# A change to a kernel

A Trainium2 kernel in Tile for eight cores. Each change is traced through the code before it is run; then its result is given, and at the end why.

## The inputs

From the reference program:

~~~python
kernel_name = 'mk_adj_preln_d4_adj_r2_ef943c'
~~~

The reference program's inputs, by name, type and shape, before any split over the cores:

~~~text
x: bfloat16 [8192, 64]
adj: bfloat16 [8192, 8192]
L0_gnn_u: bfloat16 [8192, 64]
L1_gnn_W: bfloat16 [128, 64]
L1_gnn_b: bfloat16 [64]
L2_gnn_W: bfloat16 [64, 64]
L3_gnn_W: bfloat16 [64, 128]
~~~

## The kernel

This version passes the check below.

~~~python
import concourse.tile as tile
from concourse import mybir
from concourse.masks import make_identity
F32 = mybir.dt.float32
BF16 = mybir.dt.bfloat16
ACT = mybir.ActivationFunctionType
ALU = mybir.AluOpType
NP = 4
LN_EPS = 1e-5
L2_EPS = 1e-12
KEEP_T = 0.1
GATHER = "R (g c) f -> S (R c) g f"
TINY = 1e-30
def input_shard_spec():
    rows = ("core_a", "core_b", "hbm")
    return {"x": (rows, None), "adj": (rows, None), "L0_gnn_u": (rows, None)}
def kernel(tc: tile.TileContext, ins: dict, outs: list) -> None:
    nc = tc.nc
    x_d, adj_d, u_d = ins["x"], ins["adj"], ins["L0_gnn_u"]
    w1_d, b1_d, w2_d, w3_d = ins["L1_gnn_W"], ins["L1_gnn_b"], ins["L2_gnn_W"], ins["L3_gnn_W"]
    out_d = outs[0]
    from contextlib import ExitStack
    with ExitStack() as st:
        cst = st.enter_context(tc.sbuf_pool(name="cst", bufs=1))
        big = st.enter_context(tc.sbuf_pool(name="big", bufs=1))
        wk = st.enter_context(tc.sbuf_pool(name="wk", bufs=2))
        st_stage = st.enter_context(ExitStack())
        stage = st_stage.enter_context(tc.sbuf_pool(name="stage", bufs=3))
        ps_t = st.enter_context(tc.psum_pool(name="ps_t", bufs=1))
        ps_y = st.enter_context(tc.psum_pool(name="ps_y", bufs=1))
        ps_z = st.enter_context(tc.psum_pool(name="ps_z", bufs=3))
        E = mybir.EngineType
        st.enter_context(tc.manual_schedule(engines={E.PE, E.DVE, E.Activation, E.SP, E.Pool}))
        xb = cst.tile([128, 2 * NP, 65], BF16, name="xb")
        nc.gpsimd.memset(xb[:, :, 64:65], 1.0)
        T = [big.tile([128, 32, 256], F32, name=f"T{p}") for p in range(NP)]
        Tb = [t[:].bitcast(BF16).rearrange("k w (i e) -> k w i e", e=2) for t in T]
        quad = T[3][0:64, 0:5].bitcast(BF16)
        quads = [quad[:, 2 * k:2 * k + 2].rearrange("q w (p a f) -> q (w p) a f", a=2, f=128) for k in range(2)]
        for dst, src in zip(quads, (x_d, u_d)):
            nc.scalar.dma_start(
                out=dst.rearrange("q p a f -> q p (a f)"), in_=src[:, :].rearrange("(p q r) f -> q p (r f)", p=NP, r=4)
            )
        h0_all = big.tile([128, 8, NP, 2, 65], BF16, name="h0_all")
        hA = [[big.tile([128, 8, 2, 64], BF16, name=f"hA{l}_{p}") for p in range(NP)] for l in range(3)]
        eps = cst.tile([128, 1], F32, name="eps")
        nc.gpsimd.memset(eps[:], LN_EPS)
        warm = cst.tile([128, 1], F32, name="warm")
        nc.scalar.sqrt(warm[:], eps[:])
        id32 = cst.tile([128, 128], F32, name="id32")
        make_identity(nc, id32[:])
        idb = cst.tile([128, 128], BF16, name="idb")
        nc.gpsimd.tensor_copy(idb[:], id32[:])
        sel = quad[:, 4, 0:256].rearrange("q (a o b) -> q a o b", a=2, b=2)
        nc.gpsimd.memset(sel, 0.0)
        for a in range(2):
            nc.gpsimd.tensor_copy(sel[:, a, :, a], id32[0:64, 0:64])
        def spread(k):
            pt = ps_z.tile([128, 2 * NP, 64], F32, name=f"sp{k}", tag="z")
            for a in range(2):
                nc.tensor.matmul(
                    pt[:].rearrange("q m f -> q (m f)"), sel[:, a].rearrange("q o b -> q (o b)"), quads[k][:, :, a, :],
                    start=a == 0, stop=a == 1,
                )
            return pt[:]
        shared = [h0_all[:]] + [t[:] for l in hA for t in l]
        st_cc = st.enter_context(ExitStack())
        cc = st_cc.enter_context(
            tc.collective(replica_groups=[list(range(8))], shared_outs=shared, sems=4 + 3 * NP)
        )
        sem_i = [0]
        def share(dst_tile, dst, src, pat, **sizes):
            s = cc.sems[sem_i[0]]
            sem_i[0] += 1
            inc = cc.remote_dma_broadcast_einops(dst, src, remote_sem=s, repeat=pat, sizes=sizes or None)
            cc.wait_inc(s, inc, acquire=[dst_tile])
        w1b = cst.tile([128, 64], BF16, name="w1b")
        w1a = cst.tile([128, 2, 64], BF16, name="w1a")
        b1 = cst.tile([128, 64], BF16, name="b1")
        nc.gpsimd.memset(w1a[:], 0.0)
        w2s = cst.tile([128, 64], BF16, name="w2s")
        w3n = cst.tile([64, 4, 64], BF16, name="w3n")
        w3 = cst.tile([128, 2, 2, 64], BF16, name="w3")
        nc.gpsimd.memset(w3[:], 0.0)
        def load_weights():
            dma = nc.sync.dma_start
            for hlf in range(2):
                dma(out=w1a[64 * hlf:64 * hlf + 64, hlf, :], in_=w1_d[0:64, :])
            dma(out=b1[:], in_=b1_d[None, :].broadcast_to([128, 64]))
            for dst, src in ((w1b, w1_d[64:128, :]), (w2s, w2_d[:, :])):
                for hlf in range(2):
                    dma(out=dst[64 * hlf:64 * hlf + 64, :], in_=src)
        def load_w3():
            for k in range(2):
                nc.sync.dma_start(
                    out=w3n[:, 2 * k:2 * k + 2, :], in_=w3_d[:, None, 64 * k:64 * k + 64].broadcast_to([64, 2, 64])
                )
        adj_v = adj_d[:, :].rearrange("(p b i s) (k h x) -> p s k h i b x", p=NP, b=4, s=2, k=4, h=2)
        adj_r = adj_d[:, :].rearrange("(p b i s) (k x) -> p s b k i x", p=NP, b=4, s=2, k=4)
        stages = {}
        by_cols = range(8, 14)
        def by_rows(c):
            return stages[c][:].rearrange("q b h x -> q (b h x)").rearrange("q (b h x) -> q b h x", b=2, h=2)
        def load(c):
            p, t, half = c // 4, (c // 2) % 2, c % 2
            sg = stages[c] = stage.tile([128, 4, 2, 256], F32, name="sg")
            if c in by_cols:
                for k in range(4):
                    for h in range(2):
                        nc.sync.dma_start(
                            out=sg[32 * k:32 * k + 32, :, h, :].bitcast(BF16),
                            in_=adj_v[p, t, k, h, :, :, 512 * half:512 * half + 512],
                        )
                return
            if c == 15:
                for x in range(2):
                    for b in range(2):
                        for h in range(2):
                            cols = slice(1024 * h + 512 * x, 1024 * h + 512 * x + 512)
                            nc.sync.dma_start(out=sg[:, 2 * x + b, h].bitcast(BF16), in_=adj_r[p, t, 2 + b, :, :, cols])
                return
            for b in range(2):
                nc.sync.dma_start(
                    out=by_rows(c)[:, b].bitcast(BF16).rearrange("q h x -> q (h x)"), in_=adj_r[p, t, 2 * half + b]
                )
        def tr(c, bb):
            p, t, half = c // 4, (c // 2) % 2, c % 2
            if c in by_cols:
                for b in (2 * bb, 2 * bb + 1):
                    i0 = 128 * t + 32 * b
                    src = stages[c][:, b].rearrange("q h (w c) -> q w h c", w=16)
                    nc.vector.transpose(T[p][:, 16 * half:16 * half + 16, i0:i0 + 32], src)
                return
            i0 = 128 * t + 32 * (2 * half + bb)
            if c == 15:
                for b, k, n in [(0, 0, 16)] + [(1, k, 4) for k in range(0, 16, 4)]:
                    src = stages[c][:, 2 * bb + b].rearrange("q h (w c) -> q w h c", w=16)
                    i0 = 128 * t + 64 + 32 * b
                    nc.vector.transpose(T[p][:, 16 * bb + k:16 * bb + k + n, i0:i0 + 32], src[:, k:k + n])
                return
            src = by_rows(c)[:, bb].rearrange("q h (w c) -> q w h c", w=32)
            nc.vector.transpose(T[p][:, :, i0:i0 + 32], src)
        def ln_stats(xs, n):
            bs = wk.tile([128, n, 6], F32, name=f"bs{n}")
            mv = wk.tile([128, n, 2], F32, name=f"mv{n}")
            for k in range(n):
                nc.vector.bn_stats(bs[:, k, :], xs[:, k, :])
            for k in range(n):
                nc.vector.bn_aggr(mv[:, k, :], bs[:, k, :])
            return mv
        def ln_sd(mv, n):
            sd = wk.tile([128, n], F32, name=f"sd{n}")
            nc.scalar.activation(sd[:], mv[:, :, 1], ACT.Sqrt, bias=eps[:, 0:1])
            return sd
        def ln_center(xs, mv, n):
            xm = wk.tile([128, n, 64], F32, name=f"xm{n}")
            nc.vector.tensor_tensor(xm[:], xs, mv[:, :, 0:1].broadcast_to([128, n, 64]), op=ALU.subtract)
            return xm
        def ln_scale(dst, xm, sd, n, scale=None):
            rs = wk.tile([128, n, 1], F32, name=f"rs{n}")
            nc.vector.reciprocal(rs[:, :, 0], sd[:])
            if scale is not None:
                nc.vector.tensor_tensor(rs[:, :, 0], rs[:, :, 0], scale, op=ALU.mult)
            nc.vector.scalar_tensor_tensor(dst, xm[:], 0.0, rs[:].broadcast_to([128, n, 64]), op0=ALU.max, op1=ALU.mult)
        keep = cst.tile([128, 8, 64], F32, name="keep")
        h0 = cst.tile([128, 8, 65], BF16, name="h0")
        nc.gpsimd.memset(h0[:, :, 64:65], 1.0)
        xs_all = cst.tile([128, 2 * NP, 65], F32, name="xs_all")
        xs = [xs_all[:, 2 * p:2 * p + 2, 0:64] for p in range(NP)]
        for c in range(3):
            load(c)
        xb8, ub8 = spread(0), spread(1)
        mv = ln_stats(xb8, 8)
        sd = ln_sd(mv, 8)
        nc.vector.tensor_scalar(keep[:], ub8, KEEP_T, 1.0 / (1.0 - KEEP_T), op0=ALU.is_ge, op1=ALU.mult)
        hx = xs_all[:, :, 0:64]
        nc.vector.tensor_tensor(hx, xb8, mv[:, :, 0:1].broadcast_to([128, 8, 64]), op=ALU.subtract)
        nc.vector.scalar_tensor_tensor(hx, hx, 0.0, keep[:], op0=ALU.max, op1=ALU.mult)
        nc.scalar.copy(xb[:, :, 0:64], xb8)
        rs = cst.tile([128, 8, 1], F32, name="rs0")
        nc.vector.reciprocal(rs[:, :, 0], sd[:])
        nc.vector.tensor_tensor(h0[:, :, 0:64], hx, rs[:].broadcast_to([128, 8, 64]), op=ALU.mult)
        share(h0_all[:], h0_all[:].rearrange("k g p e f -> k g (p e f)"), h0[:].rearrange("q k f -> q (k f)"), GATHER, g=8)
        degc = [cst.tile([128, 2], F32, name=f"degc{p}") for p in range(NP)]
        d1 = [xs_all[:, 2 * p:2 * p + 2, 64] for p in range(NP)]
        e2 = [cst.tile([128, 2], F32, name=f"e2{p}") for p in range(NP)]
        dinv = [cst.tile([128, 2], F32, name=f"dinv{p}") for p in range(NP)]
        rdeg = [cst.tile([128, 2], F32, name=f"rdeg{p}") for p in range(NP)]
        ho = [[cst.tile([128, 2, 64], BF16, name=f"ho{l}_{p}") for p in range(NP)] for l in range(3)]
        dg = [cst.tile([128, 2, 128], BF16, name=f"dg{p}") for p in range(NP)]
        sbd = [cst.tile([128, 128], BF16, name=f"sbd{p}") for p in range(NP)]
        c3 = [keep[:, 2 * p:2 * p + 2, :] for p in range(NP)]
        yP = {}
        zP = {}
        v = {}
        def share_h(l, p):
            share(hA[l][p][:], hA[l][p][:].rearrange("k g e f -> k g (e f)"), ho[l][p][:].rearrange("q s f -> q (s f)"), GATHER, g=8)
        def share_tile(p, t):
            share(hA[0][p][:, :, t, :], hA[0][p][:, :, t, :], ho[0][p][:, t, :], GATHER, g=8)
        def y_tile(l, p):
            if (l, p) not in yP:
                yP[l, p] = ps_y.tile([128, 256], F32, name=f"y{p}", tag=f"y{p}")
            return yP[l, p]
        started = set()
        def mm_unit(l, jp, ip, last=False, mid=None, half=None, js=None, at=6):
            y = y_tile(l, ip)
            lo, hi = (0, 256) if half is None else (128 * half, 128 * half + 128)
            blocks = [(g, e) for g in range(8) for e in range(2) if js is None or e == js]
            for n, (g, e) in enumerate(blocks):
                if n == at and mid is not None:
                    mid()
                s = n % 2
                first = (l, ip, s) not in started
                started.add((l, ip, s))
                nc.tensor.matmul(
                    y[64 * s:64 * s + 64, lo:hi],
                    hA[l][jp][:, g, e, :],
                    Tb[ip][:, 8 * jp + g, lo:hi, e],
                    start=first,
                    stop=last and n + 2 >= len(blocks),
                    skip_group_check=True,
                )
        def self_unit(l, ip):
            y = y_tile(l, ip)
            for s in range(2):
                assert (l, ip, s) in started
                nc.tensor.matmul(
                    y[64 * s:64 * s + 64, 128 * s:128 * s + 128], ho[l][ip][:, s, :], idb[:],
                    start=False, stop=False, skip_group_check=True,
                )
        def rows_t(dst, src, diag):
            pt = ps_t.tile([128, 128], F32, name="pth", tag="tr")
            for s in range(2):
                nc.tensor.matmul(pt[64 * s:64 * s + 64, :], src[:, s, :], diag[s], start=True, stop=True, skip_group_check=True)
            nc.scalar.copy(dst[:], pt[:])
        wide = [False]
        def col_mm(out, lhsT, rhs, start, stop):
            n = 1 if wide[0] else 2
            for h in range(n):
                part = slice(128 // n * h, 128 // n * (h + 1))
                nc.tensor.matmul(out[part], lhsT[:, part], rhs, start=start, stop=stop, skip_group_check=True)
        def y_copy(l, p):
            ysb = v["ysb", p] = wk.tile([128, 256], BF16, name="ysb")
            y = y_tile(l, p)
            nc.scalar.copy(ysb[:], y[:])
        def z_mm(z, p, w, start):
            for t in range(2):
                col_mm(z[:, t, :], v["ysb", p][:, 128 * t:128 * t + 128], w[:], start and t == 0, True)
        pls = {}
        def l0_mm(p, t, half):
            if half == 0:
                if t == 0 or p >= 2:
                    pls[p, t] = ps_z.tile([128, 2, 65], F32, name="pl", tag="z")
                else:
                    pls[p, t] = pls[p, 0]
                nc.tensor.matmul(
                    pls[p, t][:, t, :], idb[:], xb[:, 2 * p + t, :],
                    start=t == 0 or p >= 2, stop=False, skip_group_check=True,
                )
            pl = pls[p, t]
            for w in range(16 * half, 16 * half + 16):
                jp, g = divmod(w, 8)
                for e in range(2):
                    nc.tensor.matmul(
                        pl[:, t, :],
                        Tb[p][:, w, 128 * t:128 * t + 128, e],
                        h0_all[:, g, jp, e, :],
                        start=False,
                        stop=w == 31 and e == 1,
                        skip_group_check=True,
                    )
        def l0_b(p, t, n):
            k = 2 * p + t
            pl = pls[p, t][:, t:t + n, :]
            v["mv", p, t] = mv = ln_stats(pl[:, :, 0:64], n)
            v["sd", p, t] = ln_sd(mv, n)
            if p < 2:
                nc.scalar.copy(xs_all[:, k:k + n, :], pl)
                xm = v["xm", p, t] = wk.tile([128, n, 64], F32, name=f"xm{n}")
                nc.gpsimd.tensor_tensor(xm[:], xs_all[:, k:k + n, 0:64], mv[:, :, 0:1].broadcast_to([128, n, 64]), op=ALU.subtract)
            else:
                v["xm", p, t] = ln_center(pl[:, :, 0:64], mv, n)
                nc.scalar.copy(xs_all[:, k:k + n, :], pl)
        def l0_s(p, t, n):
            ln_scale(ho[0][p][:, t:t + n, :], v["xm", p, t], v["sd", p, t], n)
            if n == 2:
                share_h(0, p)
            else:
                share_tile(p, t)
        def l0_act(p, t):
            x = xs[p][:, t, :]
            cols = cst.tile([128, 5], F32, name=f"la_{p}{t}")
            sm, nm, sq, sd, rs = [cols[:, k:k + 1] for k in range(5)]
            jk = wk.tile([128, 1, 64], F32, name="xm1")
            nc.scalar.activation(x, pls[p, t][:, t, 0:64], ACT.Identity, accum_out=sm)
            nc.scalar.copy(d1[p][:, t:t + 1], pls[p, t][:, t, 64:65])
            nc.gpsimd.tensor_scalar(nm, sm, -1.0 / 64, None, op0=ALU.mult)
            nc.scalar.activation(jk[:, 0, :], x, ACT.Square, bias=nm, accum_out=sq)
            nc.scalar.activation(sd, sq, ACT.Sqrt, bias=eps[:, 0:1], scale=1.0 / 64)
            nc.scalar.activation(jk[:, 0, :], x, ACT.Relu, bias=nm)
            def finish():
                nc.vector.reciprocal(rs, sd)
                nc.scalar.activation(ho[0][p][:, t, :], jk[:, 0, :], ACT.Copy, scale=rs)
                share_tile(p, t)
            v["finish", p, t] = finish
        sqd = [cst.tile([128, 2], F32, name=f"sqd{p}") for p in range(NP)]
        pos = [cst.tile([128, 2], F32, name=f"pos{p}") for p in range(NP)]
        def l0_c(p):
            g = nc.gpsimd
            g.tensor_scalar(degc[p][:], d1[p], 1.0, None, op0=ALU.max)
            for t in range(2):
                g.tensor_scalar(dg[p][:, t, :], idb[:], degc[p][:, t:t + 1], None, op0=ALU.mult)
            g.tensor_scalar(sqd[p][:], d1[p], TINY, None, op0=ALU.max)
            ec = wk.tile([128, 2], F32, name="ec")
            g.tensor_scalar(ec[:], degc[p][:], L2_EPS, None, op0=ALU.mult)
            g.tensor_tensor(e2[p][:], ec[:], ec[:], op=ALU.mult)
            g.tensor_scalar(pos[p][:], d1[p], 0.0, None, op0=ALU.is_gt)
            if p < 3:
                nc.scalar.sqrt(sqd[p][:], sqd[p][:])
        def l0_d(p):
            nc.vector.reciprocal(rdeg[p][:], d1[p])
            nc.vector.reciprocal(sqd[p][:], sqd[p][:])
            nc.vector.tensor_tensor(dinv[p][:], sqd[p][:], pos[p][:], op=ALU.mult)
        def l1_t(p):
            rows_t(sbd[p], ho[0][p], [dg[p][:, s, :] for s in range(2)])
        def l1_pre(p):
            l0_c(p)
            l1_t(p)
        zt = []
        def l1_z0(p):
            if p == 0:
                for t in range(2):
                    zt.append(ps_z.tile([128, 64], F32, name=f"zt{t}", tag="z"))
                    col_mm(zt[t][:], sbd[p], w1a[:, t, :], True, False)
                    col_mm(zt[t][:], dg[p][:, t, :], b1[:], False, False)
                return
            z = zP[0, p] = ps_z.tile([128, 2, 64], F32, name="z1", tag="z")
            col_mm(z[:].rearrange("q s f -> q (s f)"), sbd[p], w1a[:].rearrange("k s f -> k (s f)"), True, False)
            for t in range(2):
                col_mm(z[:, t, :], dg[p][:, t, :], b1[:], False, False)
        def l1_z(p):
            l1_z0(p)
            z_mm(zP[0, p], p, w1b, False)
        def w3_prep():
            pt = ps_t.tile([128, 2, 128], BF16, name="pt", tag="tr")
            for k in range(2):
                nc.tensor.transpose(pt[:, k, 0:64], w3n[:, 2 * k:2 * k + 2, :].rearrange("o h f -> o (h f)"), idb[0:64, 0:64])
            v["w3t"] = pt
        def w3_copy():
            pt = v["w3t"]
            for k in range(2):
                rows = slice(64 * k, 64 * k + 64)
                nc.scalar.copy(w3[rows, k, 0, :], pt[rows, 1, 0:64])
                nc.scalar.copy(w3[rows, k, 1, :], pt[rows, 0, 0:64])
        def keep_warm(n):
            pt = ps_t.tile([128, 512], F32, name="ptw", tag="tr")
            for _ in range(n):
                nc.tensor.matmul(pt[:], idb[:], h0_all[:, 0:4].rearrange("k g p e f -> k (g p e f)")[:, 0:512], start=True, stop=True)
        plan = {}
        def at(c, bb, f, *a):
            plan.setdefault((c, bb), []).append(lambda: f(*a))
        for c in range(14):
            if c in by_cols:
                at(c, 1, l0_mm, c // 4, (c // 2) % 2, c % 2)
            elif c % 2:
                for half in range(2):
                    at(c, 1, l0_mm, c // 4, (c // 2) % 2, half)
        for p in range(2):
            at(4 * p + 4, 0, l0_b, p, 0, 2)
            at(4 * p + 4, 1, l0_s, p, 0, 2)
        for t in range(2):
            at(9 + 2 * t, 1, l0_act, 2, t)
            at(10 + 2 * t, t, lambda t=t: v["finish", 2, t]())
        at(13, 1, l0_act, 3, 0)
        at(15, 0, lambda: v["finish", 3, 0]())
        u = lambda c, bb, jp, ip, **k: at(c, bb, lambda: mm_unit(0, jp, ip, **k))
        u(6, 0, 0, 0)
        at(6, 1, l1_pre, 0)
        u(8, 0, 0, 1)
        at(8, 0, keep_warm, 7)
        u(8, 1, 0, 2, half=0)
        at(8, 1, keep_warm, 4)
        u(9, 1, 1, 0), u(9, 1, 1, 1), u(9, 1, 1, 2, half=0)
        at(10, 1, l1_pre, 1)
        at(13, 1, self_unit, 0, 2)
        u(10, 1, 0, 2, half=1), u(10, 1, 1, 2, half=1)
        at(10, 1, w3_prep)
        at(10, 1, w3_copy)
        at(10, 1, self_unit, 0, 0)
        at(10, 1, self_unit, 0, 1)
        for ip in range(3):
            u(11, 1, 2, ip, js=0)
        u(12, 1, 0, 3, half=0), u(12, 1, 1, 3, half=0)
        at(13, 0, l1_pre, 2)
        u(13, 1, 2, 3, js=0, half=0)
        for ip in range(3):
            u(13, 1, 2, ip, js=1)
        for c in range(16):
            for bb in range(2):
                tr(c, bb)
                if bb == 1 and c < 12:
                    load(c + 3)
                for f in plan.get((c, bb), []):
                    f()
                if bb == 1 and c == 3:
                    load_w3()
                if (c, bb) == (12, 1):
                    load(15)
                    load_weights()
        mm_unit(0, 2, 3, js=1, half=0)
        for k in range(2):
            l0_mm(3, 1, k)
        l0_b(3, 1, 1)
        l0_s(3, 1, 1)
        for jp in range(3):
            mm_unit(0, jp, 3, half=1)
        l1_z0(0)
        mm_unit(0, 3, 0, js=0)
        for p in range(3):
            l0_d(p)
        l0_c(3)
        st_stage.close()
        wk = st.enter_context(tc.sbuf_pool(name="wk2", bufs=2))
        def l1_r(p):
            o = v["o", p] = wk.tile([128, 2, 64], F32, name="o1")
            for k in range(2):
                nc.scalar.activation(o[:, k, :], zP[0, p][:, k, :], ACT.Relu)
        def l1_a(p):
            o = v["o", p]
            ss = v["ss", p] = wk.tile([128, 2], F32, name="ss")
            jk = wk.tile([128, 2, 64], F32, name="jk")
            for k in range(2):
                nc.vector.scalar_tensor_tensor(jk[:, k, :], o[:, k, :], 0.0, o[:, k, :], op0=ALU.add, op1=ALU.mult, accum_out=ss[:, k:k + 1])
            nc.vector.tensor_tensor(ss[:], ss[:], e2[p][:], op=ALU.max)
        def l1_q(p):
            ss = v["ss", p]
            nc.scalar.sqrt(ss[:], ss[:])
        def l1_b(p):
            o, ss = v["o", p], v["ss", p]
            nc.vector.reciprocal(ss[:], ss[:])
            for k in range(2):
                nc.vector.scalar_tensor_tensor(xs[p][:, k, :], o[:, k, :], ss[:, k:k + 1], xs[p][:, k, :], op0=ALU.mult, op1=ALU.add)
        def ln_a(p):
            v["mv", p] = mv = ln_stats(xs[p], 2)
            v["sd", p] = ln_sd(mv, 2)
        def ln_b(l, p, scale=None):
            if scale is None:
                xm = ln_center(xs[p], v["mv", p], 2)
            else:
                xm = wk.tile([128, 2, 64], F32, name="xm2")
                for k in range(2):
                    nc.vector.tensor_scalar(xm[:, k, :], xs[p][:, k, :], v["mv", p][:, k, 0:1], scale[:, k:k + 1], op0=ALU.subtract, op1=ALU.mult)
            ln_scale(ho[l][p][:], xm, v["sd", p], 2)
            if l < 2:
                share_h(l, p)
        def l1_n(p):
            ln_b(1, p, dinv[p][:])
        def p0_copy(k):
            ysb = v["ysb0", k] = wk.tile([128, 128], BF16, name="ysbh")
            nc.scalar.copy(ysb[:], y_tile(0, 0)[:, 128 * k:128 * k + 128])
        def p0_z(k):
            col_mm(zt[k][:], v["ysb0", k], w1b[:], False, True)
            nc.scalar.activation(o0[k][:], zt[k][:], ACT.Relu)
        t0 = lambda name, k, cols: wk.tile([128, cols], F32, name=f"{name}_{k}")
        o0 = [t0("o0", k, 64) for k in range(2)]
        ss0 = [t0("ss0", k, 1) for k in range(2)]
        xm0 = [t0("xm0", k, 64) for k in range(2)]
        mv0 = [t0("mv0", k, 2) for k in range(2)]
        bs0 = [t0("bs0", k, 6) for k in range(2)]
        sd0 = [t0("sd0", k, 1) for k in range(2)]
        x0 = [xs[0][:, k, :] for k in range(2)]
        def p0_acc(k):
            jk = wk.tile([128, 64], F32, name="jk0")
            nc.vector.scalar_tensor_tensor(jk[:], o0[k][:], 0.0, o0[k][:], op0=ALU.add, op1=ALU.mult, accum_out=ss0[k][:])
        def p0_max(k):
            nc.vector.tensor_tensor(ss0[k][:], ss0[k][:], e2[0][:, k:k + 1], op=ALU.max)
            nc.scalar.sqrt(ss0[k][:], ss0[k][:])
        def p0_x(k):
            nc.vector.scalar_tensor_tensor(x0[k], o0[k][:], ss0[k][:], x0[k], op0=ALU.mult, op1=ALU.add)
        def p0_agg(k):
            nc.vector.bn_aggr(mv0[k][:], bs0[k][:])
            nc.scalar.activation(sd0[k][:], mv0[k][:, 1:2], ACT.Sqrt, bias=eps[:, 0:1])
        def p0_cen(k):
            nc.vector.tensor_scalar(xm0[k][:], x0[k], mv0[k][:, 0:1], dinv[0][:, k:k + 1], op0=ALU.subtract, op1=ALU.mult)
        def p0_out(k):
            nc.vector.tensor_scalar(ho[1][0][:, k, :], xm0[k][:], 0.0, sd0[k][:], op0=ALU.max, op1=ALU.mult)
            dst = hA[1][0][:, :, k, :]
            share(dst, dst, ho[1][0][:, k, :], GATHER, g=8)
        mm_unit(0, 3, 0, js=1, half=0, last=True)
        p0_copy(0)
        mm_unit(0, 3, 1, js=0)
        p0_z(0)
        mm_unit(0, 3, 0, js=1, half=1, last=True)
        p0_copy(1)
        p0_acc(0)
        p0_max(0)
        mm_unit(0, 3, 1, js=1, last=True)
        p0_z(1)
        nc.scalar.sqrt(sqd[3][:], sqd[3][:])
        nc.vector.reciprocal(ss0[0][:], ss0[0][:])
        p0_x(0)
        y_copy(0, 1)
        p0_acc(1)
        nc.vector.bn_stats(bs0[0][:], x0[0])
        p0_max(1)
        p0_agg(0)
        mm_unit(0, 3, 2)
        self_unit(0, 3)
        l1_t(3)
        l1_z(1)
        l1_r(1)
        y_copy(0, 2)
        p0_cen(0)
        nc.vector.reciprocal(ss0[1][:], ss0[1][:])
        nc.vector.reciprocal(sd0[0][:], sd0[0][:])
        p0_out(0)
        p0_x(1)
        l1_a(1)
        nc.vector.bn_stats(bs0[1][:], x0[1])
        p0_agg(1)
        l1_q(1)
        p0_cen(1)
        nc.vector.reciprocal(sd0[1][:], sd0[1][:])
        p0_out(1)
        mm_unit(0, 3, 3, last=True)
        y_copy(0, 3)
        l1_z(2)
        l1_r(2)
        l1_b(1)
        ln_a(1)
        mm_unit(1, 0, 0, js=0)
        mm_unit(1, 0, 1, js=0)
        l1_z(3)
        l1_r(3)
        l1_n(1)
        l1_a(2)
        l1_q(2)
        l0_d(3)
        l1_b(2)
        ln_a(2)
        l1_a(3)
        l1_q(3)
        l1_n(2)
        l1_b(3)
        ln_a(3)
        l1_n(3)
        def l2_a(p):
            z = zP[1, p]
            for k in range(2):
                nc.vector.scalar_tensor_tensor(xs[p][:, k, :], z[:, k, :], dinv[p][:, k:k + 1], xs[p][:, k, :], op0=ALU.mult, op1=ALU.add)
            ln_a(p)
            ln_b(2, p)
        def l2_c(p):
            v["sbh", p] = wk.tile([128, 128], BF16, name="sbh")
            if wide[0]:
                pt = ps_t.tile([128, 128], F32, name="pth", tag="tr")
                nc.tensor.matmul(pt[:], ho[2][p][:].rearrange("q s f -> q (s f)"), idb[:], start=True, stop=True)
                nc.scalar.copy(v["sbh", p][:], pt[:])
            else:
                rows_t(v["sbh", p], ho[2][p], [idb[:]] * 2)
        def l2_d(p):
            zw = ps_z.tile([128, 2, 2, 64], F32, name="zw", tag="z")
            col_mm(zw[:].rearrange("q s c f -> q (s c f)"), v["sbh", p], w3[:].rearrange("k s c f -> k (s c f)"), True, True)
            g3 = wk.tile([128, 2, 64], BF16, name="g3")
            nc.scalar.copy(g3[:], zw[:, :, 0, :])
            share(hA[2][p][:], hA[2][p][:].rearrange("k g e f -> k g (e f)"), g3[:].rearrange("q s f -> q (s f)"), GATHER, g=8)
            nc.vector.tensor_tensor(c3[p], zw[:, :, 1, :], xs[p], op=ALU.add)
        def l2_z(p):
            zP[1, p] = ps_z.tile([128, 2, 64], F32, name="z2", tag="z")
            z_mm(zP[1, p], p, w2s, True)
        for ip in range(2, NP):
            mm_unit(1, 0, ip, js=0)
        for ip in range(NP):
            mm_unit(1, 0, ip, js=1)
        def l2_end(p):
            self_unit(1, p)
            y_copy(1, p)
        def l2_za(p):
            l2_z(p)
            l2_a(p)
        mm_unit(1, 1, 0)
        mm_unit(1, 1, 1)
        mm_unit(1, 1, 2)
        mm_unit(1, 2, 0)
        mm_unit(1, 2, 1)
        mm_unit(1, 3, 0, last=True)
        l2_end(0)
        mm_unit(1, 1, 3, mid=lambda: l2_za(0), at=14)
        mm_unit(1, 3, 1, last=True)
        l2_end(1)
        mm_unit(1, 2, 2, mid=lambda: l2_za(1), at=14)
        mm_unit(1, 3, 2, last=True, mid=lambda: l2_c(0), at=6)
        l2_end(2)
        mm_unit(1, 2, 3, mid=lambda: l2_d(0), at=6)
        l2_za(2)
        mm_unit(1, 3, 3, last=True, mid=lambda: l2_c(1), at=2)
        l2_end(3)
        wide[0] = True
        accs = {}
        def nat_unit(jp, ip, t=None, mid=None, at=4):
            key = (ip, t)
            first = key not in accs
            if first:
                tag = "y0" if key == (3, 1) else f"y{ip}"
                accs[key] = ps_y.tile([128, 2, 64], F32, name=f"acc{ip}", tag=tag)
            for g in range(8):
                for e in range(2):
                    if (g, e) == (at // 2, at % 2) and mid is not None:
                        mid()
                    for k in range(2) if t is None else [t]:
                        nc.tensor.matmul(
                            accs[key][:, k, :],
                            Tb[ip][:, 8 * jp + g, 128 * k:128 * k + 128, e],
                            hA[2][jp][:, g, e, :],
                            start=first,
                            stop=jp == 3 and g == 7 and e == 1,
                            skip_group_check=True,
                        )
                        first = False
        nat_unit(0, 0, mid=lambda: l2_d(1))
        l2_za(3)
        late = st.enter_context(tc.sbuf_pool(name="late", bufs=1))
        runs = [2, 2, 2, 4]
        xg = [late.tile([128 // a, 8, a, 128], BF16, name=f"xg{p}") for p, a in enumerate(runs)]
        out_v = [out_d[:, :].rearrange("(r p q a s) f -> p q r (a s f)", r=8, p=NP, a=a, s=2)[p] for p, a in enumerate(runs)]
        xo = {}
        def l3_x(p, k, z):
            nc.vector.scalar_tensor_tensor(xo[p][:, k, :], z, rdeg[p][:, k:k + 1], c3[p][:, k, :], op0=ALU.mult, op1=ALU.add)
        def l3_store(p):
            nc.sync.dma_start(out=out_v[p], in_=xg[p][:].rearrange("q r a f -> q r (a f)"))
        def l3_a(p):
            xo[p] = wk.tile([128, 2, 64], BF16, name="xo")
            for k in range(2):
                l3_x(p, k, accs[p, None][:, k, :])
            share(xg[p][:], xg[p][:], xo[p][:].rearrange("q s f -> q (s f)"), "R (q a) f -> S q R a f", a=runs[p])
            l3_store(p)
        def tail(k):
            l3_x(3, k, accs[3, k][:, k, :])
            part = xg[3][:, :, :, 64 * k:64 * k + 64]
            share(part, part, xo[3][:, k, :], "R (q a) f -> S q R a f", a=runs[3])
        nat_unit(0, 1, mid=lambda: l2_c(2), at=8)
        nat_unit(0, 2, mid=lambda: l2_d(2), at=8)
        nat_unit(1, 0)
        nat_unit(1, 1, mid=lambda: l2_c(3), at=4)
        nat_unit(2, 0, mid=lambda: l2_d(3), at=0)
        st_cc.close()
        cc = st.enter_context(tc.collective(replica_groups=[list(range(8))], shared_outs=[t[:] for t in xg], sems=NP + 1))
        sem_i[0] = 0
        nat_unit(1, 2)
        nat_unit(2, 1)
        nat_unit(3, 0)
        l3_a(0)
        nat_unit(3, 1)
        l3_a(1)
        for jp in range(2, NP):
            nat_unit(jp, 2)
        l3_a(2)
        xo[3] = wk.tile([128, 2, 64], BF16, name="xo")
        for t in range(2):
            for jp in range(NP):
                nat_unit(jp, 3, t)
            tail(t)
        l3_store(3)
~~~

## The check

Each version is built for the chip and then run in the instruction-level simulator with its race detector on. The run must end, and the outputs must be finite and agree with the reference within bounds. A version can fail by a data race, a semaphore race, a deadlock, NaN or inf, wrong values, a read of memory that it has not written, or a refusal by the build. The simulator fills memory that was never written with NaN and refuses most reads of bytes that still belong to an earlier tile. Tile gives a tile its slot at its first write; tiles of one tag take their slots in the order in which the code first writes them, while other ready work may be reordered; a deadlock over slots is found when the kernel is built.

## Change 1, to the kernel above

~~~diff
--- before.py
+++ after.py
@@ -88,8 +88,7 @@
                 dma(out=w1a[64 * hlf:64 * hlf + 64, hlf, :], in_=w1_d[0:64, :])
             dma(out=b1[:], in_=b1_d[None, :].broadcast_to([128, 64]))
             for dst, src in ((w1b, w1_d[64:128, :]), (w2s, w2_d[:, :])):
-                for hlf in range(2):
-                    dma(out=dst[64 * hlf:64 * hlf + 64, :], in_=src)
+                dma(out=dst[:].rearrange("(h k) f -> h k f", h=2), in_=src[None].broadcast_to([2, 64, 64]))
         def load_w3():
             for k in range(2):
                 nc.sync.dma_start(
~~~

### Trace

1. The diff has one hunk, in `load_weights`. For `w1b` and `w2s` (both `cst` tiles, [128, 64] BF16), two DMAs per tile into partitions 0-63 and 64-127 become one. The destination is `dst[:].rearrange("(h k) f -> h k f", h=2)`, of shape [2, 64, 64]. The source is `src[None].broadcast_to([2, 64, 64])`. No PSUM bank, pool tag, slot or hand-held semaphore is touched.

2. Shapes and coverage. `w1_d[64:128, :]` is [64, 64], since the first half `w1_d[0:64, :]` fills a 64-partition block of `w1a`. `w2_d[:, :]` filled 64 rows of 64 in the old loop. Each becomes [1, 64, 64] through `src[None]`, then [2, 64, 64] with step 0 on the first dim. Both sides hold 8192 elements. Index (0,0) is partition 0, (0,63) is 63, (1,0) is 64 and (1,63) is 127. In flat indexing every row is named once, with the same value as before.

3. Dtype. The old DMAs moved the same `src` into the same BF16 tile on `nc.sync`, and the new one changes neither end's dtype. No cast appears that was not there. The Trainium skill (DMA: Bandwidth & Descriptors) allows a source to repeat, so the zero step on the source is legal. The destination names each element once, so no two writes of this DMA overlap.

4. Does the destination keep its partitions? As written, dim 0 is `h`, stepping 64 partitions with count 2, and dim 1 is `k`, stepping one partition with count 64. The DMA rules of the Trainium skill warn that an SBUF-side pattern whose non-leading dim steps whole partitions is mis-addressed by the chip: the partition is taken from dim 0 only. Read literally, `k` would run inside partitions 0 and 64, leaving the other 126 partitions of `w1b` unwritten.

5. Can that literal form be avoided? The example in the rule is `(k p) f -> p k f`, whose two partition dims are swapped and cannot be joined. Here the step of `h` (64 partitions) equals the count of `k` (64) times its step (1). The two dims are therefore exactly one dim of 128 partitions at step 1, the plain tile `dst[:]`. If the destination pattern is reduced to its simplest form, it leads with 128 partitions and the hazard is gone.

6. Need both sides share a shape? The loads in `load` pair a [128, ...] destination with `adj_r[p, t, 2 * half + b]`, which carries separate `k` and `i` dims of 4 and 32. The two sides may thus have different dim lists with equal element order, so the [2, 64, 64] source does not itself force the destination to stay split. Whether the reduction happens is not in the printed lines, and this remains the one open risk.

7. Ordering. `load_weights()` runs at (12, 1). The first reader of `w1b` in the code is `p0_z(0)`, through `col_mm(zt[k][:], v["ysb0", k], w1b[:], False, True)`, issued after the whole transpose loop. `w2s` is read in `l2_z`. Tile records the write to the whole tile and makes the matmul wait for that DMA's completion. One DMA replaces two, so one completion serves all 128 partitions. Neither tile has an earlier writer, as no memset names them.

8. Neighbours on the SP queue. `load(15)` comes before, and the two `w1a` halves and `b1` come just before in the same function. Their operands are unchanged, and the `w1a` memset still precedes its DMAs. Nothing waited on the second half's DMA alone, so no wait is lost with it. A size of 64 or 2 per dim stays far below the descriptor limit.

9. Weighing. Races, semaphores, space and slots all close. The riskiest new access is the split-partition destination of `w1b`. If it were taken literally, partitions other than 0 and 64 would be unwritten at `p0_z(0)` and the failure would be an unwritten read. The line in favour is the rearrange itself, `(h k) f -> h k f`, which denotes 128 consecutive partitions in order and reduces to the plain tile. The forecast leans narrowly to a pass, with that hazard as the main alternative.

Verdict before the run: it passes the check (chance of passing: 52 in 100).

### Result

The version read memory that it had not written, or went out of bounds.

~~~text
concourse.bass_interp.WorkerFailure: Worker process crashed during simulation: 1 (exit code 1), 2 (exit code 1), 3 (exit code 1), 4 (exit code 1), 5 (exit code 1), 6 (exit code 1), 7 (exit code 1), 8 (exit code 1)
Worker 1 raised ValueError: w1b_155: access pattern [[4096, 2], [1, 4096]] at element offset 0, with 2-byte elements, spans bytes [0, 8192) of each partition, counted from the tensor's first byte there, but the tensor's bytes there are [0, 128). On trn2 a run past the end does not wrap into the next partition: it lands on whatever is allocated after the tensor in the same one. Keep the access inside the tensor, or allocate one tensor that covers the whole range
(The other workers' errors are in this exception's `raised`, and on stderr.)
~~~

## Trying a fix

Step 4 found it. The message's [[4096, 2], [1, 4096]] is h at 64 * 64 elements, then k and f joined inside a partition: 8192 bytes against the 128 of `w1b`. `dst[:]` must lead with all 128 partitions; `w2s` shares the line, so both are mended.

~~~diff
--- before.py
+++ after.py
@@ -89,5 +89,5 @@
             dma(out=b1[:], in_=b1_d[None, :].broadcast_to([128, 64]))
             for dst, src in ((w1b, w1_d[64:128, :]), (w2s, w2_d[:, :])):
-                dma(out=dst[:].rearrange("(h k) f -> h k f", h=2), in_=src[None].broadcast_to([2, 64, 64]))
+                dma(out=dst[:], in_=src[None].broadcast_to([2, 64, 64]))
         def load_w3():
             for k in range(2):
~~~

The destination now steps one partition 128 times with 64 elements in each, so it stays within 128 bytes. The source still gives rows 0 to 63 twice in order. `load` already pairs a [128, x] destination with a [4, 32, x] source. The remaining risk is how the zero-step source of [2, 64, 64], whose rows are contiguous, is matched to 128 rows; a split of the destination again would repeat the fault. Chance of passing: 86 in 100.

The patched version passed the check.

The run confirms that the plain `dst[:]` pairs with the [2, 64, 64] source: the check ended with the right values (it was not run on a chip). The patch cures the fault and keeps the change whole, with one DMA each for `w1b` and `w2s`; it adds no order and gives up nothing. The risk named in the forecast, a destination split again, did not appear. No other printed line needs the same repair.

## Why change 1 failed

The deciding rule is on the Trainium skill's DMA page: an SBUF-side DMA takes its partition from dim 0 only, and later dims run on inside that partition's row. Before the change, `dst[64 * hlf:64 * hlf + 64, :]` kept its 64 partitions in dim 0. The kernel would be wrong on a chip too: by that page the pattern mis-addresses on trn2 (not run on a chip).

The trace in hindsight. Step 4 stated the fault and step 5 then let it go, assuming that `h` and `k` would join because they are contiguous. The pair that joined was the other one: `k` steps one row, 64 elements, exactly the length of `f`. The rule in step 4 covers the pattern as written, and step 5 set it aside for a simplification that no printed line performs.

Step 6 was right that the source does not force the destination to stay split, as the patched version shows. That left the destination free to be written as the plain tile, but did not make the rearranged view equal to it. Step 6 called the reduction the open risk, yet step 9 leaned to a pass on it. Step 9 also placed a failure at the read in `p0_z(0)`; the message refuses the access pattern of the write itself, as out of bounds.

The coverage in step 2 holds only in flat indexing. So step 7's "one completion serves all 128 partitions" and step 9's claim that space closes are false: the pattern reaches only partitions 0 and 64, and in each it runs 8192 - 128 = 8064 bytes past the tile. The ordering in steps 7 and 8 hid no second fault, since the patched version keeps that order and passes.

To carry over. When several DMAs into partition blocks of one SBUF tile are folded into one, write out the SBUF side as [step, count] pairs and check that all partitions lie in dim 0 and that the later dims stay within one row's bytes. Adjacent partition dims in a `rearrange` should not be taken to merge back.
